# GRU, top-2 expert layer, causal convolution and second expert layer, with residuals

A Trainium2 kernel in raw Bass, and a series of changes to it. Each change is traced through the code, then its result is given.

The sequence of 256 time steps is cut into eight chunks of 32 steps, and the engines run them as a pipeline: in chunk c the GRU works on c, the first expert layer on c - 1, and the convolution with the second expert layer on c - 2. Two extra passes, with `gru=False`, drain the pipeline, and there the first expert layer spreads its units over four PSUM banks. TensorE does the matmuls and transposes into eight one-bank PSUM tensors, ScalarE the sigmoids, tanh and copies, VectorE the scans, transposes, ranking and gating, GpSimd keeps the hidden states, and the sync queue moves data to and from HBM. Every engine has its own instruction stream, and named semaphores with running counts order each write against the reads before and after it.

## The inputs

The reference program's inputs, by name, type and shape:

~~~text
x: float32 [4, 256, 256]
cond_2048: float32 [4, 256]
L0_cond_W_ih: float32 [256, 768]
L0_cond_W_hh: float32 [256, 768]
L0_cond_b_ih: float32 [768]
L0_cond_b_hh: float32 [768]
L0_ffn_router_w: float32 [256, 8]
L0_ffn_gate_up_w: float32 [8, 256, 256]
L0_ffn_down_w: float32 [8, 128, 256]
L0_ffn_shared_gate_w: float32 [256, 128]
L0_ffn_shared_up_w: float32 [256, 128]
L0_ffn_shared_down_w: float32 [128, 256]
L1_cond_b: float32 [256]
L1_ffn_router_w: float32 [8, 256]
L1_ffn_down_w: float32 [8, 16, 256]
L1_ffn_up_w: float32 [8, 256, 16]
~~~

## The kernel

This version passes the check below.

~~~python
from contextlib import ExitStack
import concourse.bass as bass
from concourse import mybir
F32 = mybir.dt.float32
ALU = mybir.AluOpType
ACT = mybir.ActivationFunctionType
AX = mybir.AxisListType
P = 128
B = 4
D = 256
T = 256
HALVES = D // P
STEPS = P // B
CHUNKS = T // STEPS
G3 = 3 * D
HB = HALVES * B
QUADS = 4
QF = P // QUADS
BLOCK = HALVES * QF
E0, I0 = 8, 128
E1, I1 = 8, 16
UNITS = E0 + 1
TAPS = 4
CARRY = (TAPS - 1) * B
def build(nc, x_c, small_d, bias_d, w_ih_d, w_hh_d, r0_d, gu_d, dn_d, sg_d, su_d, sd_d, r1_d, d1_d, u1_d, out_c):
    with ExitStack() as ctx:
        def sb(name, shape, dt=F32):
            return ctx.enter_context(nc.sbuf_tensor(name, shape, dt))
        def bank(name, shape):
            return ctx.enter_context(nc.psum_tensor(name, shape, F32))
        def sem(name):
            return ctx.enter_context(nc.semaphore(name))
        w_ih = sb("w_ih", [P, HALVES, G3])
        w_hh = sb("w_hh", [P, HALVES, G3])
        gate_up = sb("gate_up", [P, UNITS, HALVES, 2 * I0])
        down = sb("down", [P, UNITS, D])
        router0 = sb("router0", [P, HALVES, E0])
        proj1 = sb("proj1", [P, HALVES, E1 * I1 + E1])
        up1 = sb("up1", [P, D])
        ident = sb("ident", [P, P])
        ones = sb("ones", [P, HALVES, P])
        z_bias_rows = sb("z_bias_rows", [1, 2, D])
        z_bias = sb("z_bias", [1, D])
        r_bias = sb("r_bias", [P, HALVES])
        small = sb("small", [P, HALVES, B + 5])
        cond = small[:, :, 0:B]
        b_in, b_hn, conv_b, b_ir, b_hr = (small[:, :, B + i] for i in range(5))
        table_warm = sb("table_warm", [P, 1])
        before = sb("before", [P, E0, E0])
        hid = [sb(f"hid{i}", [P, 3 * HB + 2]) for i in range(2)]
        turned_r = sb("turned_r", [P, BLOCK])
        r_arg = sb("r_arg", [P, HALVES, B])
        z_rows = sb("z_rows", [P, BLOCK])
        cand_mul = sb("cand_mul", [P, 4 * HB])
        cand_in = sb("cand_in", [P, (STEPS - 1) * 4 * HB + 4 * BLOCK])
        cand_out = sb("cand_out", [P, 4 * HB])
        upd_mul = sb("upd_mul", [P, 3 * BLOCK])
        gi_z = sb("gi_z", [P, D])
        gi_r = sb("gi_r", [P, HALVES, STEPS, B])
        hist = sb("hist", [P, HALVES, P])
        moe0_x = sb("moe0_x", [P, HALVES, P])
        x_pre = sb("x_pre", [P, HALVES, P])
        x_res = sb("x_res", [P, HALVES, P])
        x1 = sb("x1", [P, HALVES, CARRY + P])
        logits0 = sb("logits0", [P, E0])
        sig0 = sb("sig0", [P, E0])
        pairs = sb("pairs", [P, E0, 2, E0])
        rank = sb("rank", [P, E0])
        probs = sb("probs", [P, E0])
        sig_gate = sb("sig_gate", [P, I0])
        act_gate = sb("act_gate", [P, I0])
        hidden0 = [sb(f"hidden0_{i}", [P, I0]) for i in range(2)]
        hidden0_c = [sb(f"hidden0_c_{i}", [P, P]) for i in range(2)]
        y = sb("y", [P, HALVES, P])
        hx1 = sb("hx1", [P, E1 * I1 + E1])
        top1 = sb("top1", [P, 1])
        neg_top1 = sb("neg_top1", [P, 1])
        sig_up = sb("sig_up", [P, E1])
        sig_dn = sb("sig_dn", [P, E1])
        expd = sb("expd", [P, E1])
        total = sb("total", [P, 1])
        chosen = sb("chosen", [P, E1])
        gate1 = sb("gate1", [P, E1])
        sig_hx = sb("sig_hx", [P, E1 * I1])
        act1 = sb("act1", [P, E1 * I1])
        gated1 = sb("gated1", [P, E1 * I1])
        gated1_c = sb("gated1_c", [P, P])
        out_sb = sb("out_sb", [P, HALVES, P])
        ps_r = bank("ps_r", [P, 512])
        ps_hn = bank("ps_hn", [P, 512])
        ps_z = bank("ps_z", [P, 512])
        ps_gi = bank("ps_gi", [P, 512])
        ps_gu = bank("ps_gu", [P, 512])
        ps_t = bank("ps_t", [P, 512])
        ps_moe0 = bank("ps_moe0", [P, 512])
        ps_moe1 = bank("ps_moe1", [P, 512])
        loaded_gru = sem("loaded_gru")
        loaded_in = sem("loaded_in")
        loaded_small = sem("loaded_small")
        loaded_moe = sem("loaded_moe")
        pool_const = sem("pool_const")
        cleared = sem("cleared")
        biases_ready = sem("biases_ready")
        masks_ready = sem("masks_ready")
        x_pre_loaded = sem("x_pre_loaded")
        x_res_loaded = sem("x_res_loaded")
        stored = sem("stored")
        h_ready = sem("h_ready")
        r_summed = sem("r_summed")
        hn_summed = sem("hn_summed")
        z_summed = sem("z_summed")
        r_turned = sem("r_turned")
        r_arg_ready = sem("r_arg_ready")
        z_rows_ready = sem("z_rows_ready")
        cand_parts = sem("cand_parts")
        arg_ready = sem("arg_ready")
        upd_parts = sem("upd_parts")
        hist_kept = sem("hist_kept")
        gi_used = sem("gi_used")
        gi_summed = sem("gi_summed")
        gi_z_ready = sem("gi_z_ready")
        gi_r_ready = sem("gi_r_ready")
        in_summed = sem("in_summed")
        in_ready = sem("in_ready")
        moe0_x_ready = sem("moe0_x_ready")
        logits0_summed = sem("logits0_summed")
        logits0_ready = sem("logits0_ready")
        sig0_ready = sem("sig0_ready")
        rank0_step = sem("rank0_step")
        gu_summed = sem("gu_summed")
        sig_gate_ready = sem("sig_gate_ready")
        act_gate_ready = sem("act_gate_ready")
        hidden0_ready = sem("hidden0_ready")
        hidden0_turned = sem("hidden0_turned")
        hidden0_c_ready = sem("hidden0_c_ready")
        down_summed = sem("down_summed")
        x1_ready = sem("x1_ready")
        conv_step = sem("conv_step")
        proj1_summed = sem("proj1_summed")
        hx1_ready = sem("hx1_ready")
        top1_ready = sem("top1_ready")
        exp_ready = sem("exp_ready")
        rank1_step = sem("rank1_step")
        soft_step = sem("soft_step")
        sig_hx_ready = sem("sig_hx_ready")
        act1_ready = sem("act1_ready")
        gated1_ready = sem("gated1_ready")
        gated1_turned = sem("gated1_turned")
        gated1_c_ready = sem("gated1_c_ready")
        moe1_summed = sem("moe1_summed")
        out_ready = sem("out_ready")
        carried = sem("carried")
        WARM_UPS = 5
        SMALL_LOADS, MOE_LOADS = 2, 9
        CLEARS, BIASES, POOL_CONSTS = 10, 2 + HALVES, 5
        CONV_OPS = HALVES * TAPS
        TAIL_BANKS = 4
        RANK_OPS = 4
        RANK1_OPS = 3
        SOFT_OPS = 6
        def gate_cols(w, k, gate, quad):
            cols = w[:, k, gate * D:(gate + 1) * D] if k is not None else w[:, gate * D:(gate + 1) * D]
            return cols.rearrange("p (c q f) -> p c q f", c=HALVES, q=QUADS)[:, :, quad, :]
        def gate_out(ps, quad):
            return ps[QF * quad:QF * quad + B, 0:BLOCK].rearrange("p (c f) -> p c f", c=HALVES)
        def slot(buf, slots, i):
            return buf.rearrange("p (b c n) -> p c b n", c=HALVES, n=slots)[:, :, :, i]
        def hid_cols(i, k=None):
            h = slot(hid[i % 2][:, 2:2 + 3 * HB], 3, 0)
            return h if k is None else h[:, k, :]
        def turned_slot(buf, slots, i):
            return buf.rearrange("p (f c n) -> p c f n", c=HALVES, n=slots)[:, :, :, i]
        def halves_of(block):
            return block.rearrange("p (c f) -> p c f", c=HALVES)
        def step_slots(i, half):
            steps = cand_in[:, 0:STEPS * 4 * HB].rearrange("p (s b c n) -> p s b c n", s=STEPS, b=B, c=HALVES)
            return steps[:, :, :, half, i]
        def runs_after(n, least):
            return not isinstance(n, int) or n >= least
        FIRST_LOOP, LAST_LOOP = 2, CHUNKS - 2
        def iterations(eng, run):
            run(0, gru=True, pre=True, moe0=False, moe1=False)
            run(1, gru=True, pre=True, moe0=True, moe1=False)
            with eng.Fori(FIRST_LOOP, LAST_LOOP + 1) as c:
                run(c, gru=True, pre=True, moe0=True, moe1=True)
            run(CHUNKS - 1, gru=True, pre=False, moe0=True, moe1=True)
            run(CHUNKS, gru=False, pre=False, moe0=True, moe1=True)
            run(CHUNKS + 1, gru=False, pre=False, moe0=False, moe1=True)
        def turn_at(gru):
            return 3 if gru else 8
        def down_at(gru):
            return 5 if gru else 11
        TAIL_STEPS = 3 * (UNITS - 1) + down_at(False) + 1
        def gu_bank(u, gru):
            return ps_gu if gru else (ps_gu, ps_z, ps_r, ps_hn)[u % TAIL_BANKS]
        def moe1_step(s, moe0, gru):
            return s - 6 if moe0 and not gru else s
        def turned_bank(u, gru):
            return ps_t if gru or u % 2 == 0 else ps_gi
        def rank0_at(gru):
            return 2 if gru else 1
        def unit_of(s, at):
            u, rest = divmod(s - at, 3)
            return u if rest == 0 and 0 <= u < UNITS else None
        block = ctx.enter_context(nc.Block())
        @block.sync
        def _(sp):
            sp.dma_start(small[:, :, :], small_d).then_inc(loaded_small, 16)
            sp.dma_start(z_bias_rows[:, :, :], bias_d).then_inc(loaded_small, 16)
            sp.dma_start(x_pre[:, :, :], x_c[0].rearrange("p (c t) -> p c t", c=HALVES)).then_inc(x_pre_loaded, 16)
            sp.dma_start(w_ih[:, :, :], w_ih_d).then_inc(loaded_in, 16)
            sp.dma_start(w_hh[:, :, :], w_hh_d).then_inc(loaded_gru, 16)
            def run(c, gru, pre, moe0, moe1):
                if pre:
                    sp.wait_ge(in_summed, c + 1)
                    sp.dma_start(x_pre[:, :, :], x_c[c + 1].rearrange("p (c t) -> p c t", c=HALVES))\
                      .then_inc(x_pre_loaded, 16)
                if isinstance(c, int) and c == 0:
                    sp.dma_start(gate_up[:, 1:UNITS, :, :], gu_d).then_inc(loaded_moe, 16)
                    sp.dma_start(down[:, 1:UNITS, :], dn_d).then_inc(loaded_moe, 16)
                    sp.dma_start(router0[:, :, :], r0_d).then_inc(loaded_moe, 16)
                    sp.dma_start(gate_up[:, 0, :, 0:I0], sg_d).then_inc(loaded_moe, 16)
                    sp.dma_start(gate_up[:, 0, :, I0:2 * I0], su_d).then_inc(loaded_moe, 16)
                    sp.dma_start(down[:, 0, :], sd_d).then_inc(loaded_moe, 16)
                    sp.dma_start(proj1[:, :, 0:E1 * I1], d1_d).then_inc(loaded_moe, 16)
                    sp.dma_start(proj1[:, :, E1 * I1:E1 * I1 + E1], r1_d).then_inc(loaded_moe, 16)
                    sp.dma_start(up1[:, :], u1_d).then_inc(loaded_moe, 16)
                if moe0:
                    if runs_after(c, 2):
                        sp.wait_ge(x1_ready, c - 1)
                    sp.dma_start(x_res[:, :, :], x_c[c - 1].rearrange("p (c t) -> p c t", c=HALVES))\
                      .then_inc(x_res_loaded, 16)
                if moe1:
                    sp.wait_ge(out_ready, c - 1)
                    sp.dma_start(out_c[c - 2].rearrange("p (c t) -> p c t", c=HALVES), out_sb[:, :, :])\
                      .then_inc(stored, 16)
            iterations(sp, run)
            sp.wait_ge(stored, 16 * CHUNKS)
        @block.gpsimd
        def _(pool):
            nc.gpsimd.memset(ident[:, :], 0.0).then_inc(pool_const, 1)
            nc.gpsimd.memset(before[:, :, :], 1.0).then_inc(pool_const, 1)
            nc.gpsimd.memset(ones[:, :, :], 1.0).then_inc(pool_const, 1)
            pool.wait_ge(pool_const, 3)
            nc.gpsimd.affine_select(out=ident[:, :], in_=ident[:, :], compare_op=ALU.not_equal, fill=1.0, base=0,
                                    pattern=[[-1, P]], channel_multiplier=1).then_inc(pool_const, 1)
            nc.gpsimd.affine_select(out=before[:, :, :], in_=before[:, :, :], compare_op=ALU.is_gt, fill=0.0, base=0,
                                    pattern=[[1, E0], [-1, E0]], channel_multiplier=0).then_inc(pool_const, 1)
            def run(c, gru, pre, moe0, moe1):
                if not gru:
                    return
                for s in range(STEPS):
                    pool.wait_ge(h_ready, STEPS * c + s + 2)
                    nc.gpsimd.tensor_tensor(hist[:, :, B * s:B * s + B], hid_cols(s + 1), ones[:, :, 0:B], ALU.mult)\
                      .then_inc(hist_kept, 1)
                if isinstance(c, int) and c == CHUNKS - 1:
                    return
                if runs_after(c, 1):
                    pool.wait_ge(gu_summed, UNITS * c)
                pool.wait_ge(hist_kept, STEPS * (c + 1))
                nc.gpsimd.tensor_tensor(moe0_x[:, :, :], hist[:, :, :], ones[:, :, :], ALU.mult)\
                  .then_inc(moe0_x_ready, 1)
                pool.wait_ge(moe0_x_ready, c + 1)
            iterations(pool, run)
        @block.scalar
        def _(act):
            def copy_gi_z(q):
                act.wait_ge(gi_summed, q + 1)
                if runs_after(q, 1):
                    act.wait_ge(gi_used, q)
                nc.scalar.activation(gi_z[:, :], ps_gi[:, 0:D], ACT.Copy).then_inc(gi_z_ready, 1)
            def place_gi_r(q):
                for half in range(HALVES):
                    nc.scalar.activation(
                        gi_r[:, half, :, :],
                        ps_gi[:, D + half * P:D + (half + 1) * P].rearrange("p (s b) -> p s b", b=B),
                        ACT.Identity, bias=r_bias[:, half:half + 1]).then_inc(gi_r_ready, 1)
            def place_in(q):
                act.wait_ge(in_summed, q + 1)
                for half in range(HALVES):
                    nc.scalar.activation(step_slots(2, half),
                                         ps_moe1[:, half * P:(half + 1) * P].rearrange("p (s b) -> p s b", b=B),
                                         ACT.Identity, bias=b_in[:, half:half + 1]).then_inc(in_ready, 1)
            act.wait_ge(biases_ready, BIASES)
            nc.scalar.activation(table_warm[:, :], b_in[:, 0:1], ACT.Sigmoid)
            copy_gi_z(0)
            place_gi_r(0)
            place_in(0)
            def gru_step(c, s):
                n = STEPS * c + s
                act.wait_ge(r_arg_ready, n + 1)
                nc.scalar.activation(slot(cand_mul[:, :], 4, 2), r_arg[:, :, :], ACT.Sigmoid).then_inc(cand_parts, 1)
                act.wait_ge(z_summed, n + 1)
                nc.scalar.activation(z_rows[:, :], ps_z[:, 0:BLOCK], ACT.Sigmoid).then_inc(z_rows_ready, 1)
                act.wait_ge(arg_ready, n + 1)
                four_in = cand_out[:, :].rearrange("p (j four) -> p j four", four=4)[:, :, 2:4]
                trip_out = hid[s % 2][:, 2:2 + 3 * HB].rearrange("p (j three) -> p j three", three=3)[:, :, 1:3]
                nc.scalar.activation(trip_out, four_in, ACT.Tanh, scale=-1.0).then_inc(upd_parts, 1)
            def run(c, gru, pre, moe0, moe1):
                for s in range(STEPS if gru else TAIL_STEPS):
                    if gru:
                        gru_step(c, s)
                    if moe0:
                        q = c - 1
                        if s == rank0_at(gru):
                            act.wait_ge(logits0_ready, q + 1)
                            nc.scalar.activation(sig0[:, :], logits0[:, :], ACT.Sigmoid).then_inc(sig0_ready, 1)
                        u = unit_of(s, 1)
                        if u is not None:
                            n = UNITS * q + u
                            act.wait_ge(gu_summed, n + 1)
                            if u == 0:
                                if runs_after(q, 1):
                                    act.wait_ge(hidden0_ready, n)
                                nc.scalar.activation(sig_gate[:, :], gu_bank(u, gru)[:, 0:I0], ACT.Sigmoid)\
                                  .then_inc(sig_gate_ready, 1)
                            else:
                                act.wait_ge(hidden0_ready, n)
                                if u == 1:
                                    act.wait_ge(rank0_step, RANK_OPS * (q + 1))
                                nc.scalar.activation(sig_gate[:, :], gu_bank(u, gru)[:, 0:I0], ACT.Sigmoid,
                                                     scale=probs[:, u - 1:u]).then_inc(sig_gate_ready, 1)
                        u = unit_of(s, turn_at(gru))
                        if u is not None:
                            n = UNITS * q + u
                            act.wait_ge(hidden0_turned, n + 1)
                            free = n if gru or u == 0 else n - 1
                            if runs_after(free, 1):
                                act.wait_ge(down_summed, free)
                            nc.scalar.activation(hidden0_c[u % 2][:, :], turned_bank(u, gru)[:, 0:P], ACT.Copy)\
                              .then_inc(hidden0_c_ready, 1)
                    if moe1:
                        q = c - 2
                        step = moe1_step(s, moe0, gru)
                        if step == 13:
                            act.wait_ge(top1_ready, 2 * (q + 1))
                            nc.scalar.activation(sig_up[:, :], hx1[:, E1 * I1:E1 * I1 + E1], ACT.Sigmoid,
                                                 bias=neg_top1[:, 0:1]).then_inc(exp_ready, 1)
                            nc.scalar.activation(sig_dn[:, :], hx1[:, E1 * I1:E1 * I1 + E1], ACT.Sigmoid,
                                                 bias=top1[:, 0:1], scale=-1.0).then_inc(exp_ready, 1)
                            nc.scalar.activation(sig_hx[:, :], hx1[:, 0:E1 * I1], ACT.Sigmoid).then_inc(sig_hx_ready, 1)
                        if step == 19:
                            act.wait_ge(gated1_turned, q + 1)
                            nc.scalar.activation(gated1_c[:, :], ps_moe1[:, D:D + P], ACT.Copy).then_inc(gated1_c_ready, 1)
                    if pre:
                        if s == STEPS - 2:
                            copy_gi_z(c + 1)
                        if s == STEPS - 1:
                            place_gi_r(c + 1)
                            place_in(c + 1)
            iterations(act, run)
        @block.vector
        def _(dve):
            for part in (ps_r[:, 0:BLOCK], ps_hn[:, 0:BLOCK], ps_z[:, 0:BLOCK], cand_mul[:, :], upd_mul[:, 0:3 * HB], hid[0][:, :], hid[1][:, :], x1[:, :, 0:CARRY]):
                nc.vector.memset(part, 0.0).then_inc(cleared, 1)
            for half in range(HALVES):
                nc.vector.memset(step_slots(3, half), 0.0).then_inc(cleared, 1)
            dve.wait_ge(loaded_small, 16 * SMALL_LOADS)
            nc.vector.tensor_tensor(z_bias[:, :], z_bias_rows[:, 0, :], z_bias_rows[:, 1, :], ALU.add)\
              .then_inc(biases_ready, 1)
            nc.vector.tensor_tensor(r_bias[:, :], b_ir, b_hr, ALU.add).then_inc(biases_ready, 1)
            dve.wait_ge(cleared, CLEARS)
            nc.vector.memset(slot(cand_mul[:, :], 4, 1), 1.0).then_inc(masks_ready, 1)
            nc.vector.memset(slot(cand_mul[:, :], 4, 3), -1.0).then_inc(masks_ready, 1)
            nc.vector.memset(slot(upd_mul[:, 0:3 * HB], 3, 1), 1.0).then_inc(masks_ready, 1)
            nc.vector.tensor_copy(hid_cols(0), cond).then_inc(h_ready, 1)
            for half in range(HALVES):
                nc.vector.tensor_copy(step_slots(0, half), b_hn[:, half:half + 1, None].to_broadcast([P, STEPS, B]))\
                  .then_inc(biases_ready, 1)
            dve.wait_ge(biases_ready, BIASES)
            dve.wait_ge(masks_ready, 3)
            dve.wait_ge(pool_const, POOL_CONSTS)
            def turn_rh(c, n, s):
                dve.wait_ge(r_summed, n + 1)
                nc.vector.transpose(turned_r[:, :], ps_r[:, 0:BLOCK]).then_inc(r_turned, 1)
                if s == 0:
                    dve.wait_ge(gi_r_ready, HALVES * (c + 1))
                dve.wait_ge(r_turned, n + 1)
                nc.vector.tensor_tensor(r_arg[:, :, :], halves_of(turned_r[:, :])[:, :, 0:B], gi_r[:, :, s, :], ALU.add)\
                  .then_inc(r_arg_ready, 1)
                dve.wait_ge(hn_summed, n + 1)
                nc.vector.transpose(turned_slot(cand_in[:, 4 * HB * s:4 * HB * s + 4 * BLOCK], 4, 1),
                                    halves_of(ps_hn[:, 0:BLOCK])).then_inc(cand_parts, 1)
            def candidate(c, n, s):
                dve.wait_ge(cand_parts, 2 * (n + 1))
                if s == 0:
                    dve.wait_ge(in_ready, HALVES * (c + 1))
                nc.vector.tensor_tensor_scan(cand_out[:, :], cand_mul[:, :], cand_in[:, 4 * HB * s:4 * HB * (s + 1)],
                                             0.0, ALU.mult, ALU.add).then_inc(arg_ready, 1)
            def turn_z(n):
                dve.wait_ge(z_rows_ready, n + 1)
                nc.vector.transpose(turned_slot(upd_mul[:, :], 3, 2), halves_of(z_rows[:, :])).then_inc(upd_parts, 1)
            def update(n, s):
                dve.wait_ge(upd_parts, 2 * (n + 1))
                if runs_after(n, 2):
                    dve.wait_ge(hist_kept, n - 1)
                nc.vector.tensor_tensor_scan(hid[(s + 1) % 2][:, 0:3 * HB], upd_mul[:, 0:3 * HB],
                                             hid[s % 2][:, 2:2 + 3 * HB], 0.0, ALU.mult, ALU.add).then_inc(h_ready, 1)
            def compare(values, which, op):
                at_j = values[:, None, :].to_broadcast([P, E0, E0])
                at_e = values[:, :, None].to_broadcast([P, E0, E0])
                return nc.vector.tensor_tensor(pairs[:, :, which, :], at_j, at_e, op)
            def unit_hidden(q, u, gru):
                n = UNITS * q + u
                ps_unit = gu_bank(u, gru)
                dve.wait_ge(sig_gate_ready, n + 1)
                if u == 0:
                    nc.vector.tensor_tensor(act_gate[:, :], ps_unit[:, 0:I0], sig_gate[:, :], ALU.mult)\
                      .then_inc(act_gate_ready, 1)
                else:
                    nc.vector.scalar_tensor_tensor(act_gate[:, :], ps_unit[:, 0:I0], probs[:, u - 1:u], sig_gate[:, :],
                                                   ALU.mult, ALU.mult).then_inc(act_gate_ready, 1)
                dve.wait_ge(act_gate_ready, n + 1)
                turned_units = n if gru or u == 0 else n - 1
                if runs_after(turned_units, 1):
                    dve.wait_ge(hidden0_turned, turned_units)
                if u == 0:
                    nc.vector.tensor_tensor(hidden0[u % 2][:, :], ps_unit[:, I0:2 * I0], act_gate[:, :], ALU.mult)\
                      .then_inc(hidden0_ready, 1)
                else:
                    nc.vector.scalar_tensor_tensor(hidden0[u % 2][:, :], ps_unit[:, I0:2 * I0], probs[:, u - 1:u],
                                                   act_gate[:, :], ALU.mult, ALU.mult).then_inc(hidden0_ready, 1)
            def moe0_part(q, s, gru):
                if s == rank0_at(gru):
                    dve.wait_ge(logits0_summed, q + 1)
                    nc.vector.tensor_copy(logits0[:, :], ps_t[:, 0:E0]).then_inc(logits0_ready, 1)
                if s == rank0_at(gru) + 1:
                    dve.wait_ge(logits0_ready, q + 1)
                    compare(logits0, 0, ALU.is_gt)
                    compare(logits0, 1, ALU.is_equal).then_inc(rank0_step, 1)
                    dve.wait_ge(rank0_step, RANK_OPS * q + 1)
                    nc.vector.tensor_tensor(pairs[:, :, 1, :], pairs[:, :, 1, :], before[:, :, :], ALU.mult)\
                      .then_inc(rank0_step, 1)
                if s == rank0_at(gru) + 2:
                    dve.wait_ge(rank0_step, RANK_OPS * q + 2)
                    nc.vector.tensor_reduce(rank[:, :], pairs[:, :, :, :], AX.XY, ALU.add).then_inc(rank0_step, 1)
                    dve.wait_ge(rank0_step, RANK_OPS * q + 3)
                    dve.wait_ge(sig0_ready, q + 1)
                    nc.vector.scalar_tensor_tensor(probs[:, :], rank[:, :], 1.5, sig0[:, :], ALU.is_lt, ALU.mult)\
                      .then_inc(rank0_step, 1)
                u = unit_of(s, 2)
                if u is not None:
                    unit_hidden(q, u, gru)
                if s == (STEPS - 2 if gru else TAIL_STEPS - 1):
                    dve.wait_ge(down_summed, UNITS * (q + 1))
                    dve.wait_ge(x_res_loaded, 16 * (q + 1))
                    if runs_after(q, 1):
                        dve.wait_ge(carried, q)
                    nc.vector.tensor_tensor(x1[:, :, CARRY:CARRY + P],
                                            ps_moe0[:, 0:D].rearrange("p (c t) -> p c t", c=HALVES), x_res[:, :, :],
                                            ALU.add).then_inc(x1_ready, 1)
            def conv(q, tap):
                for half in range(HALVES):
                    src = x1[:, half, B * tap:B * tap + P]
                    w = cond[:, half, tap:tap + 1]
                    if tap == 0:
                        if runs_after(q, 1):
                            dve.wait_ge(proj1_summed, q)
                        nc.vector.tensor_scalar(y[:, half, :], src, w, conv_b[:, half:half + 1], ALU.mult, ALU.add)\
                          .then_inc(conv_step, 1)
                    else:
                        dve.wait_ge(conv_step, CONV_OPS * q + HALVES * (tap - 1) + half + 1)
                        nc.vector.scalar_tensor_tensor(y[:, half, :], src, w, y[:, half, :], ALU.mult, ALU.add)\
                          .then_inc(conv_step, 1)
            def moe1_part(q, s):
                if s == 0:
                    dve.wait_ge(x1_ready, q + 1)
                if s in (0, 1, 6, 7):
                    conv(q, (0, 1, 6, 7).index(s))
                logits = hx1[:, E1 * I1:E1 * I1 + E1]
                if s == 12:
                    dve.wait_ge(proj1_summed, q + 1)
                    nc.vector.tensor_copy(hx1[:, :], ps_moe1[:, 0:E1 * I1 + E1]).then_inc(hx1_ready, 1)
                    dve.wait_ge(hx1_ready, q + 1)
                    nc.vector.tensor_reduce(top1[:, :], logits, AX.X, ALU.max).then_inc(top1_ready, 1)
                    compare(logits, 0, ALU.is_gt)
                    dve.wait_ge(top1_ready, 2 * q + 1)
                    nc.vector.tensor_scalar(neg_top1[:, :], top1[:, :], -1.0, None, ALU.mult).then_inc(top1_ready, 1)
                if s == 13:
                    compare(logits, 1, ALU.is_equal).then_inc(rank1_step, 1)
                    dve.wait_ge(rank1_step, RANK1_OPS * q + 1)
                    nc.vector.tensor_tensor(pairs[:, :, 1, :], pairs[:, :, 1, :], before[:, :, :], ALU.mult)\
                      .then_inc(rank1_step, 1)
                if s == 15:
                    dve.wait_ge(exp_ready, 2 * (q + 1))
                    nc.vector.reciprocal(sig_dn[:, :], sig_dn[:, :]).then_inc(soft_step, 1)
                    dve.wait_ge(rank1_step, RANK1_OPS * q + 2)
                    nc.vector.tensor_reduce(rank[:, :], pairs[:, :, :, :], AX.XY, ALU.add).then_inc(rank1_step, 1)
                    dve.wait_ge(soft_step, SOFT_OPS * q + 1)
                    nc.vector.tensor_tensor(expd[:, :], sig_up[:, :], sig_dn[:, :], ALU.mult).then_inc(soft_step, 1)
                    dve.wait_ge(soft_step, SOFT_OPS * q + 2)
                    nc.vector.tensor_reduce(total[:, :], expd[:, :], AX.X, ALU.add).then_inc(soft_step, 1)
                    dve.wait_ge(rank1_step, RANK1_OPS * (q + 1))
                    nc.vector.scalar_tensor_tensor(chosen[:, :], rank[:, :], 1.5, expd[:, :], ALU.is_lt, ALU.mult)\
                      .then_inc(soft_step, 1)
                if s == 16:
                    dve.wait_ge(soft_step, SOFT_OPS * q + 3)
                    nc.vector.reciprocal(total[:, :], total[:, :]).then_inc(soft_step, 1)
                    dve.wait_ge(sig_hx_ready, q + 1)
                    nc.vector.tensor_tensor(act1[:, :], hx1[:, 0:E1 * I1], sig_hx[:, :], ALU.mult)\
                      .then_inc(act1_ready, 1)
                    dve.wait_ge(soft_step, SOFT_OPS * q + 5)
                    nc.vector.tensor_scalar(gate1[:, :], chosen[:, :], total[:, 0:1], None, ALU.mult)\
                      .then_inc(soft_step, 1)
                if s == 18:
                    dve.wait_ge(act1_ready, q + 1)
                    dve.wait_ge(soft_step, SOFT_OPS * (q + 1))
                    nc.vector.tensor_tensor(gated1[:, :].rearrange("p (e i) -> p e i", e=E1),
                                            act1[:, :].rearrange("p (e i) -> p e i", e=E1),
                                            gate1[:, :, None].to_broadcast([P, E1, I1]), ALU.mult)\
                      .then_inc(gated1_ready, 1)
                if s == 24:
                    dve.wait_ge(moe1_summed, q + 1)
                    if runs_after(q, 1):
                        dve.wait_ge(stored, 16 * q)
                    nc.vector.tensor_tensor(out_sb[:, :, :], ps_moe1[:, 0:D].rearrange("p (c t) -> p c t", c=HALVES),
                                            x1[:, :, CARRY:CARRY + P], ALU.add).then_inc(out_ready, 1)
                if s == 25:
                    nc.vector.tensor_copy(x1[:, :, 0:CARRY], x1[:, :, P:P + CARRY]).then_inc(carried, 1)
            def run(c, gru, pre, moe0, moe1):
                for s in range(STEPS if gru else TAIL_STEPS):
                    if gru:
                        n = STEPS * c + s
                        turn_rh(c, n, s)
                        candidate(c, n, s)
                        turn_z(n)
                        update(n, s)
                    if moe0:
                        moe0_part(c - 1, s, gru)
                    if moe1:
                        moe1_part(c - 2, moe1_step(s, moe0, gru))
            iterations(dve, run)
        @block.tensor
        def _(pe):
            def input_z(q, s):
                n = STEPS * q + s
                if s == 0:
                    pe.wait_ge(gi_z_ready, q + 1)
                if runs_after(n, 1):
                    pe.wait_ge(z_rows_ready, n)
                for quad in range(QUADS):
                    last = nc.tensor.matmul(gate_out(ps_z, quad), ident[:, B * s:B * s + B],
                                            gate_cols(gi_z, None, 0, quad), start=True, stop=False,
                                            skip_group_check=True)
                if s == STEPS - 1:
                    last.then_inc(gi_used, 1)
            def gru_step(c, s):
                n = STEPS * c + s
                pe.wait_ge(h_ready, n + 1)
                for ps, gate, summed in ((ps_r, 0, r_summed), (ps_hn, 2, hn_summed), (ps_z, 1, z_summed)):
                    for k in range(HALVES):
                        for quad in range(QUADS):
                            last = nc.tensor.matmul(gate_out(ps, quad), hid_cols(s, k), gate_cols(w_hh, k, gate, quad),
                                                    start=(gate != 1 and k == 0), stop=(k == HALVES - 1),
                                                    skip_group_check=True)
                    last.then_inc(summed, 1)
            COLS = D // P
            PRE_PARTS = COLS + HALVES * COLS + HALVES * HALVES
            def pre_rz(q, j):
                if j == 0:
                    if runs_after(q, 1):
                        pe.wait_ge(gi_z_ready, q)
                        pe.wait_ge(gi_r_ready, HALVES * q)
                if j == COLS:
                    pe.wait_ge(x_pre_loaded, 16 * (q + 1))
                k, col = j // COLS - 1, j % COLS
                if k < 0:
                    nc.tensor.matmul(ps_gi[:, P * col:P * (col + 1)], ones[0:1, 0, :], z_bias[0:1, P * col:P * (col + 1)],
                                     start=(col == 0), stop=False, skip_group_check=True)
                elif k < HALVES:
                    nc.tensor.matmul(ps_gi[:, P * col:P * (col + 1)], x_pre[:, k, :],
                                     w_ih[:, k, D + P * col:D + P * (col + 1)], start=False, stop=(k == HALVES - 1),
                                     skip_group_check=True)
                else:
                    half, k = divmod(j - COLS - HALVES * COLS, HALVES)
                    last = nc.tensor.matmul(ps_gi[:, D + half * P:D + (half + 1) * P],
                                            w_ih[:, k, half * P:(half + 1) * P], x_pre[:, k, :], start=False,
                                            stop=(k == HALVES - 1), skip_group_check=True)
                if j == PRE_PARTS - 1:
                    last.then_inc(gi_summed, 1)
            def pre_in(q, j, moe1_done):
                half, k = j // HALVES, j % HALVES
                if j == 0:
                    if runs_after(q, 1):
                        pe.wait_ge(in_ready, HALVES * q)
                    if moe1_done is not None:
                        pe.wait_ge(out_ready, moe1_done)
                last = nc.tensor.matmul(ps_moe1[:, half * P:(half + 1) * P],
                                        w_ih[:, k, 2 * D + half * P:2 * D + (half + 1) * P], x_pre[:, k, :],
                                        start=(j == 0), stop=(k == HALVES - 1), skip_group_check=True)
                if j == 2 * HALVES - 1:
                    last.then_inc(in_summed, 1)
            def moe0_logits(q, x):
                if runs_after(q, 1):
                    pe.wait_ge(hidden0_c_ready, UNITS * q)
                for k in range(HALVES):
                    last = nc.tensor.matmul(ps_t[:, 0:E0], x[:, k, :], router0[:, k, :], start=(k == 0),
                                            stop=(k == HALVES - 1))
                last.then_inc(logits0_summed, 1)
            def moe0_part(q, s, gru):
                x = moe0_x if gru else hist
                if s == 0 and gru:
                    pe.wait_ge(moe0_x_ready, q + 1)
                elif s == 0:
                    pe.wait_ge(hist_kept, T)
                    moe0_logits(q, x)
                u = unit_of(s, 0)
                if u is not None:
                    n = UNITS * q + u - (0 if gru else TAIL_BANKS - 1)
                    if runs_after(n, 1):
                        pe.wait_ge(hidden0_ready, n)
                    nc.tensor.matmul(gu_bank(u, gru)[:, 0:2 * I0], x[:, 0, :], gate_up[:, u, 0, :], start=True,
                                     stop=False)
                u = unit_of(s, 1)
                if u is not None:
                    last = nc.tensor.matmul(gu_bank(u, gru)[:, 0:2 * I0], x[:, 1, :], gate_up[:, u, 1, :],
                                            start=False, stop=True)
                    last.then_inc(gu_summed, 1)
                if s == 2 and gru:
                    moe0_logits(q, x)
                u = unit_of(s, turn_at(gru))
                if u is not None:
                    n = UNITS * q + u
                    pe.wait_ge(hidden0_ready, n + 1)
                    if u == 0:
                        pe.wait_ge(logits0_ready, q + 1)
                    else:
                        pe.wait_ge(hidden0_c_ready, n if gru else n - 1)
                    nc.tensor.transpose(turned_bank(u, gru)[:, 0:P], hidden0[u % 2][:, :], ident[:, :]).then_inc(hidden0_turned, 1)
                u = unit_of(s, down_at(gru))
                if u is not None:
                    n = UNITS * q + u
                    pe.wait_ge(hidden0_c_ready, n + 1)
                    if u == 0 and runs_after(q, 1):
                        pe.wait_ge(x1_ready, q)
                    for half in range(HALVES):
                        last = nc.tensor.matmul(ps_moe0[:, half * P:(half + 1) * P],
                                                down[:, u, half * P:(half + 1) * P], hidden0_c[u % 2][:, :],
                                                start=(u == 0 and half == 0), stop=(u == UNITS - 1),
                                                skip_group_check=True)
                    last.then_inc(down_summed, 1)
            def moe1_part(q, s):
                if s in (8, 10):
                    k = (8, 10).index(s)
                    if k == 0:
                        pe.wait_ge(conv_step, CONV_OPS * (q + 1))
                        placed = min(q + 3, CHUNKS) if isinstance(q, int) else q + 3
                        pe.wait_ge(in_ready, HALVES * placed)
                        if runs_after(q, 1):
                            pe.wait_ge(out_ready, q)
                    last = nc.tensor.matmul(ps_moe1[:, 0:E1 * I1 + E1], y[:, k, :], proj1[:, k, :], start=(k == 0),
                                            stop=(k == HALVES - 1))
                    if k == HALVES - 1:
                        last.then_inc(proj1_summed, 1)
                if s == 19:
                    pe.wait_ge(gated1_ready, q + 1)
                    pe.wait_ge(hx1_ready, q + 1)
                    nc.tensor.transpose(ps_moe1[:, D:D + P], gated1[:, :], ident[:, :]).then_inc(gated1_turned, 1)
                if s in (20, 22):
                    half = (20, 22).index(s)
                    if half == 0:
                        pe.wait_ge(gated1_c_ready, q + 1)
                    last = nc.tensor.matmul(ps_moe1[:, half * P:(half + 1) * P], up1[:, half * P:(half + 1) * P],
                                            gated1_c[:, :], start=(half == 0), stop=True, skip_group_check=True)
                    if half == HALVES - 1:
                        last.then_inc(moe1_summed, 1)
            RZ_AT = (1, 2, 4, 5, 7, 11, 13, 14, 16, 17)
            IN_AT = (27, 27, 28, 28)
            def pre_part(q, s, moe1_done):
                for j, at in enumerate(RZ_AT):
                    if at == s:
                        pre_rz(q, j)
                for j, at in enumerate(IN_AT):
                    if at == s:
                        pre_in(q, j, moe1_done)
            LONE_WARM_UPS = {7: 6, 18: 7}
            def keep_warm():
                nc.tensor.matmul(ps_gu[:, 0:D], ident[:, :], ones[:, :, :], start=True, stop=True)
            def run(c, gru, pre, moe0, moe1):
                if isinstance(c, int) and c == 1:
                    pe.wait_ge(loaded_moe, 16 * MOE_LOADS)
                for s in range(STEPS if gru else TAIL_STEPS):
                    if gru:
                        gru_step(c, s)
                    if moe0:
                        moe0_part(c - 1, s, gru)
                    if moe1:
                        moe1_part(c - 2, moe1_step(s, moe0, gru))
                    if pre:
                        pre_part(c + 1, s, c - 1 if moe1 else None)
                    if gru and s not in IN_AT and (s >= STEPS - 2 or not moe0):
                        keep_warm()
                    if not moe0 and not gru and s in LONE_WARM_UPS:
                        for _ in range(LONE_WARM_UPS[s]):
                            keep_warm()
                    if gru and s < STEPS - 1:
                        input_z(c, s + 1)
                    elif pre:
                        input_z(c + 1, 0)
            pe.wait_ge(pool_const, POOL_CONSTS)
            for _ in range(WARM_UPS):
                keep_warm()
            pe.wait_ge(biases_ready, BIASES)
            pe.wait_ge(cleared, CLEARS)
            for j in range(COLS):
                pre_rz(0, j)
            pe.wait_ge(loaded_in, 16)
            for j in range(COLS, PRE_PARTS):
                pre_rz(0, j)
            for j in range(2 * HALVES):
                pre_in(0, j, None)
            input_z(0, 0)
            pe.wait_ge(loaded_gru, 16)
            iterations(pe, run)
def kernel(x, cond_2048, L0_cond_W_ih, L0_cond_W_hh, L0_cond_b_ih, L0_cond_b_hh, L0_ffn_router_w, L0_ffn_gate_up_w,
           L0_ffn_down_w, L0_ffn_shared_gate_w, L0_ffn_shared_up_w, L0_ffn_shared_down_w, L1_cond_b, L1_ffn_router_w,
           L1_ffn_down_w, L1_ffn_up_w):
    import numpy as np
    import concourse.bacc as bacc
    from concourse.bass_utils import run_bass_kernel_spmd
    def halves(w):
        w = np.asarray(w)
        return w.reshape((HALVES, P) + w.shape[1:]).swapaxes(0, 1)
    chunked = np.asarray(x).reshape(B, CHUNKS, STEPS, HALVES, P).transpose(1, 4, 3, 2, 0)
    arrays = {
        "x_c": chunked.reshape(CHUNKS, P, D),
        "small": np.concatenate([halves(np.asarray(cond_2048).T)] + [
            halves(np.asarray(v))[:, :, None]
            for v in (L0_cond_b_ih[2 * D:], L0_cond_b_hh[2 * D:], L1_cond_b, L0_cond_b_ih[:D], L0_cond_b_hh[:D])], axis=2),
        "bias": np.stack([np.asarray(L0_cond_b_ih)[D:2 * D], np.asarray(L0_cond_b_hh)[D:2 * D]])[None],
        "w_ih": halves(L0_cond_W_ih),
        "w_hh": halves(L0_cond_W_hh),
        "r0": halves(L0_ffn_router_w),
        "gu": np.asarray(L0_ffn_gate_up_w).reshape(E0, HALVES, P, 2 * I0).transpose(2, 0, 1, 3),
        "dn": np.asarray(L0_ffn_down_w).transpose(1, 0, 2),
        "sg": halves(L0_ffn_shared_gate_w),
        "su": halves(L0_ffn_shared_up_w),
        "sd": np.asarray(L0_ffn_shared_down_w),
        "r1": halves(np.asarray(L1_ffn_router_w).T),
        "d1": halves(np.asarray(L1_ffn_down_w).transpose(2, 0, 1).reshape(D, E1 * I1)),
        "u1": np.asarray(L1_ffn_up_w).transpose(0, 2, 1).reshape(E1 * I1, D),
    }
    arrays = {f"in_{name}": np.ascontiguousarray(a) for name, a in arrays.items()}
    nc = bacc.Bacc("TRN2", target_bir_lowering=False, num_devices=1)
    args = [nc.dram_tensor(name, a.shape, mybir.dt.from_np(a.dtype), kind="ExternalInput").ap()
            for name, a in arrays.items()]
    out = nc.dram_tensor("out_c", (CHUNKS, P, D), F32, kind="ExternalOutput").ap()
    build(nc, *args, out)
    got = run_bass_kernel_spmd(nc, [arrays], core_ids=[0]).results[0]["out_c"]
    return got.reshape(CHUNKS, P, HALVES, STEPS, B).transpose(4, 0, 3, 2, 1).reshape(B, T, D)
~~~

## The check

Each version is built for the chip and then run in the instruction-level simulator with its race detector on. The run must end, and the outputs must be finite and agree with the reference within bounds. A version can fail by a data race (a PSUM bank conflict among them), a semaphore race, a deadlock, NaN or inf, wrong values, a read of memory that it has not written, or a refusal by the build. The simulator fills memory that was never written with NaN and refuses most reads of bytes that still belong to an earlier tile.

## Change 1, to the kernel above

~~~diff
--- before.py
+++ after.py
@@ -67,7 +67,7 @@
         pairs = sb("pairs", [P, E0, 2, E0])
         rank = sb("rank", [P, E0])
         probs = sb("probs", [P, E0])
-        sig_gate = sb("sig_gate", [P, I0])
+        sig_gate = [sb(f"sig_gate{i}", [P, I0]) for i in range(2)]
         act_gate = sb("act_gate", [P, I0])
         hidden0 = [sb(f"hidden0_{i}", [P, I0]) for i in range(2)]
         hidden0_c = [sb(f"hidden0_c_{i}", [P, P]) for i in range(2)]
@@ -187,14 +187,14 @@
             run(CHUNKS, gru=False, pre=False, moe0=True, moe1=True)
             run(CHUNKS + 1, gru=False, pre=False, moe0=False, moe1=True)
         def turn_at(gru):
-            return 3 if gru else 8
+            return 3 if gru else 5
         def down_at(gru):
-            return 5 if gru else 11
+            return 5 if gru else 8
         TAIL_STEPS = 3 * (UNITS - 1) + down_at(False) + 1
         def gu_bank(u, gru):
             return ps_gu if gru else (ps_gu, ps_z, ps_r, ps_hn)[u % TAIL_BANKS]
         def moe1_step(s, moe0, gru):
-            return s - 6 if moe0 and not gru else s
+            return s - 9 if moe0 and not gru else s
         def turned_bank(u, gru):
             return ps_t if gru or u % 2 == 0 else ps_gi
         def rank0_at(gru):
@@ -309,16 +309,16 @@
                         if u is not None:
                             n = UNITS * q + u
                             act.wait_ge(gu_summed, n + 1)
+                            left = n if gru or u == 0 else n - 1
+                            if runs_after(left, 1):
+                                act.wait_ge(hidden0_ready, left)
                             if u == 0:
-                                if runs_after(q, 1):
-                                    act.wait_ge(hidden0_ready, n)
-                                nc.scalar.activation(sig_gate[:, :], gu_bank(u, gru)[:, 0:I0], ACT.Sigmoid)\
+                                nc.scalar.activation(sig_gate[u % 2][:, :], gu_bank(u, gru)[:, 0:I0], ACT.Sigmoid)\
                                   .then_inc(sig_gate_ready, 1)
                             else:
-                                act.wait_ge(hidden0_ready, n)
                                 if u == 1:
                                     act.wait_ge(rank0_step, RANK_OPS * (q + 1))
-                                nc.scalar.activation(sig_gate[:, :], gu_bank(u, gru)[:, 0:I0], ACT.Sigmoid,
+                                nc.scalar.activation(sig_gate[u % 2][:, :], gu_bank(u, gru)[:, 0:I0], ACT.Sigmoid,
                                                      scale=probs[:, u - 1:u]).then_inc(sig_gate_ready, 1)
                         u = unit_of(s, turn_at(gru))
                         if u is not None:
@@ -405,10 +405,10 @@
                 ps_unit = gu_bank(u, gru)
                 dve.wait_ge(sig_gate_ready, n + 1)
                 if u == 0:
-                    nc.vector.tensor_tensor(act_gate[:, :], ps_unit[:, 0:I0], sig_gate[:, :], ALU.mult)\
+                    nc.vector.tensor_tensor(act_gate[:, :], ps_unit[:, 0:I0], sig_gate[u % 2][:, :], ALU.mult)\
                       .then_inc(act_gate_ready, 1)
                 else:
-                    nc.vector.scalar_tensor_tensor(act_gate[:, :], ps_unit[:, 0:I0], probs[:, u - 1:u], sig_gate[:, :],
+                    nc.vector.scalar_tensor_tensor(act_gate[:, :], ps_unit[:, 0:I0], probs[:, u - 1:u], sig_gate[u % 2][:, :],
                                                    ALU.mult, ALU.mult).then_inc(act_gate_ready, 1)
                 dve.wait_ge(act_gate_ready, n + 1)
                 turned_units = n if gru or u == 0 else n - 1
@@ -490,10 +490,10 @@
                     nc.vector.tensor_tensor(expd[:, :], sig_up[:, :], sig_dn[:, :], ALU.mult).then_inc(soft_step, 1)
                     dve.wait_ge(soft_step, SOFT_OPS * q + 2)
                     nc.vector.tensor_reduce(total[:, :], expd[:, :], AX.X, ALU.add).then_inc(soft_step, 1)
+                if s == 16:
                     dve.wait_ge(rank1_step, RANK1_OPS * (q + 1))
                     nc.vector.scalar_tensor_tensor(chosen[:, :], rank[:, :], 1.5, expd[:, :], ALU.is_lt, ALU.mult)\
                       .then_inc(soft_step, 1)
-                if s == 16:
                     dve.wait_ge(soft_step, SOFT_OPS * q + 3)
                     nc.vector.reciprocal(total[:, :], total[:, :]).then_inc(soft_step, 1)
                     dve.wait_ge(sig_hx_ready, q + 1)
@@ -674,8 +674,8 @@
                     if at == s:
                         pre_in(q, j, moe1_done)
             LONE_WARM_UPS = {7: 6, 18: 7}
-            def keep_warm():
-                nc.tensor.matmul(ps_gu[:, 0:D], ident[:, :], ones[:, :, :], start=True, stop=True)
+            def keep_warm(blocks=2, bank=ps_gu):
+                nc.tensor.matmul(bank[:, 0:P * blocks], ident[:, :], ones[:, 0:blocks, :], start=True, stop=True)
             def run(c, gru, pre, moe0, moe1):
                 if isinstance(c, int) and c == 1:
                     pe.wait_ge(loaded_moe, 16 * MOE_LOADS)
@@ -688,8 +688,11 @@
                         moe1_part(c - 2, moe1_step(s, moe0, gru))
                     if pre:
                         pre_part(c + 1, s, c - 1 if moe1 else None)
-                    if gru and s not in IN_AT and (s >= STEPS - 2 or not moe0):
+                    if gru and (moe0 or s not in IN_AT) and (s >= STEPS - 2 or not moe0):
                         keep_warm()
+                    elif gru and not pre and (s in RZ_AT or s in IN_AT):
+                        pe.wait_ge(gi_r_ready, HALVES * CHUNKS)
+                        keep_warm(1, ps_gi)
                     if not moe0 and not gru and s in LONE_WARM_UPS:
                         for _ in range(LONE_WARM_UPS[s]):
                             keep_warm()
~~~

The change double-buffers `sig_gate`, lowers the tail values of `turn_at` and `down_at`, delays the tail's `moe1_step` to `s - 9`, moves `chosen` to step 16, and adds warm-up matmuls into `ps_gi`. Two things are to be checked: whether each unit's write of the single `act_gate` follows the previous unit's read, and whether `TAIL_STEPS` still reaches every step `moe1_part` needs to raise `out_ready` and `carried`.

`unit_hidden` writes `act_gate` behind `dve.wait_ge(sig_gate_ready, n + 1)`, and the `hidden0` instruction reads it and raises `hidden0_ready`. In the tail q = 7 and n = 63 + u. With `left = n - 1`, unit 2's sigmoid (n = 65) waits for `hidden0_ready` 64, which unit 0 raises; unit 1's read raises 65. VectorE issues unit 1 at s = 5 and unit 2 at s = 8, and `moe1_step` is -4 to -1 there, so no other VectorE work or wait lies between. `act_gate_ready` 65 covers unit 1's write, not its read.

The Trainium skill's VectorE page lets an instruction that is not held start before the earlier one ends, so queue order is no wait. Unit 1 is covered, because its sigmoid waits for `rank0_step` 32, raised behind unit 0's read. Unit 2's write of `act_gate` races unit 1's read.

`TAIL_STEPS` is 3 × 8 + 8 + 1 = 33, so chunk 8 ends at step 32 - 9 = 23. Steps 24 and 25 never run for q = 6, and `carried` stays at 6 while s = 32 waits for 7. That second fault, a deadlock, lies behind the race at s = 8.

Verdict: it fails with a data race.

Result: the version failed with a data race.

~~~text
RaceCondition: Single-core race (core 0)
WRITE(act_gate) without proper synchronization with prior op READ(act_gate) which is DVE instruction #1889, but this WRITE is only synchronized with DVE instructions through #1888.
Prior Instruction I-3843 : DVE TensorScalarPtr wait:S[hidden0_turned]>=63 out=[dt.float32@hidden0_1_set:[[128, 128], [1, 128]]] in=[dt.float32@ps_z_set+128:[[512, 128], [1, 128]], dt.float32@probs_set:[[8, 128], [1, 1]], dt.float32@act_gate_set:[[128, 128], [1, 128]]] op0=AluOpType.mult reverse0=False op1=AluOpType.mult reverse1=False apply_transpose=False is_tensor_scalar_addr=False is_scalar_tensor_tensor=True is_tensor_tensor_scan=False negate_second_output=False  update:S[hidden0_ready]++1
[cut]
~~~

## Change 2, to the kernel above

~~~diff
--- before.py
+++ after.py
@@ -490,10 +490,10 @@
                     nc.vector.tensor_tensor(expd[:, :], sig_up[:, :], sig_dn[:, :], ALU.mult).then_inc(soft_step, 1)
                     dve.wait_ge(soft_step, SOFT_OPS * q + 2)
                     nc.vector.tensor_reduce(total[:, :], expd[:, :], AX.X, ALU.add).then_inc(soft_step, 1)
+                if s == 16:
                     dve.wait_ge(rank1_step, RANK1_OPS * (q + 1))
                     nc.vector.scalar_tensor_tensor(chosen[:, :], rank[:, :], 1.5, expd[:, :], ALU.is_lt, ALU.mult)\
                       .then_inc(soft_step, 1)
-                if s == 16:
                     dve.wait_ge(soft_step, SOFT_OPS * q + 3)
                     nc.vector.reciprocal(total[:, :], total[:, :]).then_inc(soft_step, 1)
                     dve.wait_ge(sig_hx_ready, q + 1)
@@ -674,8 +674,8 @@
                     if at == s:
                         pre_in(q, j, moe1_done)
             LONE_WARM_UPS = {7: 6, 18: 7}
-            def keep_warm():
-                nc.tensor.matmul(ps_gu[:, 0:D], ident[:, :], ones[:, :, :], start=True, stop=True)
+            def keep_warm(blocks=2, bank=ps_gu):
+                nc.tensor.matmul(bank[:, 0:P * blocks], ident[:, :], ones[:, 0:blocks, :], start=True, stop=True)
             def run(c, gru, pre, moe0, moe1):
                 if isinstance(c, int) and c == 1:
                     pe.wait_ge(loaded_moe, 16 * MOE_LOADS)
@@ -688,8 +688,11 @@
                         moe1_part(c - 2, moe1_step(s, moe0, gru))
                     if pre:
                         pre_part(c + 1, s, c - 1 if moe1 else None)
-                    if gru and s not in IN_AT and (s >= STEPS - 2 or not moe0):
+                    if gru and (moe0 or s not in IN_AT) and (s >= STEPS - 2 or not moe0):
                         keep_warm()
+                    elif gru and not pre and (s in RZ_AT or s in IN_AT):
+                        pe.wait_ge(gi_r_ready, HALVES * CHUNKS)
+                        keep_warm(1, ps_gi)
                     if not moe0 and not gru and s in LONE_WARM_UPS:
                         for _ in range(LONE_WARM_UPS[s]):
                             keep_warm()
~~~

The change moves the `chosen` instruction from step 15 to step 16 and, in the last recurrent chunk, adds one-block warm-up matmuls into `ps_gi` behind a wait on `gi_r_ready`. Two things are to be checked: whether the `soft_step` counts still name the instructions their waits need, and whether the wait on `gi_r_ready` is reachable and covers every ScalarE read of `ps_gi` before it is overwritten.

`soft_step` rises six times per chunk, all on VectorE: reciprocal of `sig_dn`, `expd`, `total`, `chosen`, reciprocal of `total`, `gate1`. `chosen` now opens step 16 and is still fourth. The wait for 6q + 3 names `total`, and 6q + 5 covers `chosen` and the second reciprocal. `chosen` reads `rank` behind `rank1_step` 3(q + 1), and `expd` behind step 15's wait for 6q + 2. Layer 0 writes `rank` at s = 4, or at s = 3 in the tail, where steps 15 and 16 fall at s = 21 and 22, so nothing overwrites it between them.

The new branch needs `gru` without `pre`: chunk 7, first at s = 1. `place_gi_r` adds 2 for each q from 0 to 7, reaching 16 in ScalarE's chunk 6. `gru_step(7, 1)` already waits for `h_ready` 226, raised behind VectorE's own wait for that 16, so no circle forms. `copy_gi_z(7)` was waited for by `input_z(7, 0)` through `gi_z_ready` 8; `place_gi_r(7)` is covered by the 16. Chunk 7 reads `ps_gi` no more, and the tail's copies wait for later transposes.

Verdict: it passes the check.

Result: the version passed the check.

## Change 3, on top of change 2

~~~diff
--- before.py
+++ after.py
@@ -67,8 +67,8 @@
         pairs = sb("pairs", [P, E0, 2, E0])
         rank = sb("rank", [P, E0])
         probs = sb("probs", [P, E0])
-        sig_gate = sb("sig_gate", [P, I0])
-        act_gate = sb("act_gate", [P, I0])
+        sig_gate = [sb(f"sig_gate{i}", [P, I0]) for i in range(2)]
+        act_gate = [sb(f"act_gate{i}", [P, I0]) for i in range(2)]
         hidden0 = [sb(f"hidden0_{i}", [P, I0]) for i in range(2)]
         hidden0_c = [sb(f"hidden0_c_{i}", [P, P]) for i in range(2)]
         y = sb("y", [P, HALVES, P])
@@ -187,9 +187,9 @@
             run(CHUNKS, gru=False, pre=False, moe0=True, moe1=True)
             run(CHUNKS + 1, gru=False, pre=False, moe0=False, moe1=True)
         def turn_at(gru):
-            return 3 if gru else 8
+            return 3 if gru else 5
         def down_at(gru):
-            return 5 if gru else 11
+            return 5 if gru else 8
         TAIL_STEPS = 3 * (UNITS - 1) + down_at(False) + 1
         def gu_bank(u, gru):
             return ps_gu if gru else (ps_gu, ps_z, ps_r, ps_hn)[u % TAIL_BANKS]
@@ -309,16 +309,16 @@
                         if u is not None:
                             n = UNITS * q + u
                             act.wait_ge(gu_summed, n + 1)
+                            left = n if gru or u == 0 else n - 1
+                            if runs_after(left, 1):
+                                act.wait_ge(hidden0_ready, left)
                             if u == 0:
-                                if runs_after(q, 1):
-                                    act.wait_ge(hidden0_ready, n)
-                                nc.scalar.activation(sig_gate[:, :], gu_bank(u, gru)[:, 0:I0], ACT.Sigmoid)\
+                                nc.scalar.activation(sig_gate[u % 2][:, :], gu_bank(u, gru)[:, 0:I0], ACT.Sigmoid)\
                                   .then_inc(sig_gate_ready, 1)
                             else:
-                                act.wait_ge(hidden0_ready, n)
                                 if u == 1:
                                     act.wait_ge(rank0_step, RANK_OPS * (q + 1))
-                                nc.scalar.activation(sig_gate[:, :], gu_bank(u, gru)[:, 0:I0], ACT.Sigmoid,
+                                nc.scalar.activation(sig_gate[u % 2][:, :], gu_bank(u, gru)[:, 0:I0], ACT.Sigmoid,
                                                      scale=probs[:, u - 1:u]).then_inc(sig_gate_ready, 1)
                         u = unit_of(s, turn_at(gru))
                         if u is not None:
@@ -405,21 +405,21 @@
                 ps_unit = gu_bank(u, gru)
                 dve.wait_ge(sig_gate_ready, n + 1)
                 if u == 0:
-                    nc.vector.tensor_tensor(act_gate[:, :], ps_unit[:, 0:I0], sig_gate[:, :], ALU.mult)\
+                    nc.vector.tensor_tensor(act_gate[u % 2][:, :], ps_unit[:, 0:I0], sig_gate[u % 2][:, :], ALU.mult)\
                       .then_inc(act_gate_ready, 1)
                 else:
-                    nc.vector.scalar_tensor_tensor(act_gate[:, :], ps_unit[:, 0:I0], probs[:, u - 1:u], sig_gate[:, :],
+                    nc.vector.scalar_tensor_tensor(act_gate[u % 2][:, :], ps_unit[:, 0:I0], probs[:, u - 1:u], sig_gate[u % 2][:, :],
                                                    ALU.mult, ALU.mult).then_inc(act_gate_ready, 1)
                 dve.wait_ge(act_gate_ready, n + 1)
                 turned_units = n if gru or u == 0 else n - 1
                 if runs_after(turned_units, 1):
                     dve.wait_ge(hidden0_turned, turned_units)
                 if u == 0:
-                    nc.vector.tensor_tensor(hidden0[u % 2][:, :], ps_unit[:, I0:2 * I0], act_gate[:, :], ALU.mult)\
+                    nc.vector.tensor_tensor(hidden0[u % 2][:, :], ps_unit[:, I0:2 * I0], act_gate[u % 2][:, :], ALU.mult)\
                       .then_inc(hidden0_ready, 1)
                 else:
                     nc.vector.scalar_tensor_tensor(hidden0[u % 2][:, :], ps_unit[:, I0:2 * I0], probs[:, u - 1:u],
-                                                   act_gate[:, :], ALU.mult, ALU.mult).then_inc(hidden0_ready, 1)
+                                                   act_gate[u % 2][:, :], ALU.mult, ALU.mult).then_inc(hidden0_ready, 1)
             def moe0_part(q, s, gru):
                 if s == rank0_at(gru):
                     dve.wait_ge(logits0_summed, q + 1)
~~~

The change gives `sig_gate` and `act_gate` two buffers each, relaxes the tail's wait on `hidden0_ready` before the sigmoid by one unit, and lowers the tail values of `turn_at` and `down_at`. Two things are to be checked: whether each `sig_gate` buffer is rewritten only after its unit two back was read, and whether the shorter `TAIL_STEPS` still contains every step that `moe1_part` must run.

Unit n's sigmoid writes `sig_gate[u % 2]`. In the tail, units 1 to 8 wait for `hidden0_ready` at `left = n - 1`, the increment of unit n - 2. That unit's `hidden0` instruction stands behind `dve.wait_ge(act_gate_ready, n + 1)` for its own `act_gate` write, the instruction that read `sig_gate`, so the buffer is free. Unit 1's count, 63, covers the whole previous chunk; unit 0 and all recurrent chunks wait for n, which covers unit 8 and unit 0 sharing buffer 0. The same counts, passed on by `sig_gate_ready`, put each `act_gate` buffer's write after the read two units back. Tail units u and u - 1 lie in different banks of `gu_bank`.

`TAIL_STEPS` is 24 + 8 + 1 = 33. Chunk 8 runs steps -6 to 26 and chunk 9 runs 0 to 32. Step 25 raises `carried` to 7 at s = 31, before s = 32 waits for it. Unit 8's down matmuls fall at s = 32. TensorE issues unit u's transpose before unit u - 1's down matmuls, and ScalarE's copy of unit u needs only those of u - 2, so no circle forms.

Verdict: it passes the check.

Result: the version passed the check.

## Change 4, to the kernel above

~~~diff
--- before.py
+++ after.py
@@ -210,21 +210,20 @@
             sp.dma_start(x_pre[:, :, :], x_c[0].rearrange("p (c t) -> p c t", c=HALVES)).then_inc(x_pre_loaded, 16)
             sp.dma_start(w_ih[:, :, :], w_ih_d).then_inc(loaded_in, 16)
             sp.dma_start(w_hh[:, :, :], w_hh_d).then_inc(loaded_gru, 16)
+            sp.dma_start(gate_up[:, 1:UNITS, :, :], gu_d).then_inc(loaded_moe, 16)
+            sp.dma_start(down[:, 1:UNITS, :], dn_d).then_inc(loaded_moe, 16)
+            sp.dma_start(router0[:, :, :], r0_d).then_inc(loaded_moe, 16)
+            sp.dma_start(gate_up[:, 0, :, 0:I0], sg_d).then_inc(loaded_moe, 16)
+            sp.dma_start(gate_up[:, 0, :, I0:2 * I0], su_d).then_inc(loaded_moe, 16)
+            sp.dma_start(down[:, 0, :], sd_d).then_inc(loaded_moe, 16)
+            sp.dma_start(proj1[:, :, 0:E1 * I1], d1_d).then_inc(loaded_moe, 16)
+            sp.dma_start(proj1[:, :, E1 * I1:E1 * I1 + E1], r1_d).then_inc(loaded_moe, 16)
+            sp.dma_start(up1[:, :], u1_d).then_inc(loaded_moe, 16)
             def run(c, gru, pre, moe0, moe1):
                 if pre:
                     sp.wait_ge(in_summed, c + 1)
                     sp.dma_start(x_pre[:, :, :], x_c[c + 1].rearrange("p (c t) -> p c t", c=HALVES))\
                       .then_inc(x_pre_loaded, 16)
-                if isinstance(c, int) and c == 0:
-                    sp.dma_start(gate_up[:, 1:UNITS, :, :], gu_d).then_inc(loaded_moe, 16)
-                    sp.dma_start(down[:, 1:UNITS, :], dn_d).then_inc(loaded_moe, 16)
-                    sp.dma_start(router0[:, :, :], r0_d).then_inc(loaded_moe, 16)
-                    sp.dma_start(gate_up[:, 0, :, 0:I0], sg_d).then_inc(loaded_moe, 16)
-                    sp.dma_start(gate_up[:, 0, :, I0:2 * I0], su_d).then_inc(loaded_moe, 16)
-                    sp.dma_start(down[:, 0, :], sd_d).then_inc(loaded_moe, 16)
-                    sp.dma_start(proj1[:, :, 0:E1 * I1], d1_d).then_inc(loaded_moe, 16)
-                    sp.dma_start(proj1[:, :, E1 * I1:E1 * I1 + E1], r1_d).then_inc(loaded_moe, 16)
-                    sp.dma_start(up1[:, :], u1_d).then_inc(loaded_moe, 16)
                 if moe0:
                     if runs_after(c, 2):
                         sp.wait_ge(x1_ready, c - 1)
~~~

The change moves the nine loads counted by `loaded_moe` from the first call of `run` on the sync queue to the prologue, ahead of the wait on `in_summed`. Two things are to be checked: whether every read of `gate_up`, `down`, `router0`, `proj1` and `up1` comes after the full `loaded_moe` count, and whether the reload of `x_pre` still follows the last read of its earlier contents.

TensorE alone reads the five tensors: `gate_up`, `router0` and `down` in `moe0_part`, `proj1` and `up1` in `moe1_part`. The first `moe0_part` runs in chunk 1 and the first `moe1_part` in chunk 2. `run` opens chunk 1 with `pe.wait_ge(loaded_moe, 16 * MOE_LOADS)`, which is 144. Nine loads add 9 × 16 = 144, so the wait passes only when all nine are complete. Their destinations are disjoint slices that no other instruction writes, so starting earlier overwrites nothing. Every read follows the full count.

`x_pre` is read by `pre_rz` and then `pre_in`, whose last matmul raises `in_summed`. The Trainium skill's TensorE page says matmuls complete in program order, so count c + 1 covers all reads for chunk c. The reload keeps `sp.wait_ge(in_summed, c + 1)` in `run`.

The nine starts ahead of it carry no wait, so the sync queue reaches it. `in_summed` 1 needs `loaded_small`, `x_pre_loaded` and `loaded_in`, whose loads are issued before the nine, and never `loaded_moe`. The reload then raises `x_pre_loaded` to 32, which `pre_rz` waits for at s = 4.

Verdict: it passes the check.

Result: the version passed the check.

## Change 5, on top of change 3

~~~diff
--- before.py
+++ after.py
@@ -68,7 +68,7 @@
         rank = sb("rank", [P, E0])
         probs = sb("probs", [P, E0])
         sig_gate = [sb(f"sig_gate{i}", [P, I0]) for i in range(2)]
-        act_gate = [sb(f"act_gate{i}", [P, I0]) for i in range(2)]
+        act_gate = sb("act_gate", [P, I0])
         hidden0 = [sb(f"hidden0_{i}", [P, I0]) for i in range(2)]
         hidden0_c = [sb(f"hidden0_c_{i}", [P, P]) for i in range(2)]
         y = sb("y", [P, HALVES, P])
@@ -405,21 +405,21 @@
                 ps_unit = gu_bank(u, gru)
                 dve.wait_ge(sig_gate_ready, n + 1)
                 if u == 0:
-                    nc.vector.tensor_tensor(act_gate[u % 2][:, :], ps_unit[:, 0:I0], sig_gate[u % 2][:, :], ALU.mult)\
+                    nc.vector.tensor_tensor(act_gate[:, :], ps_unit[:, 0:I0], sig_gate[u % 2][:, :], ALU.mult)\
                       .then_inc(act_gate_ready, 1)
                 else:
-                    nc.vector.scalar_tensor_tensor(act_gate[u % 2][:, :], ps_unit[:, 0:I0], probs[:, u - 1:u], sig_gate[u % 2][:, :],
+                    nc.vector.scalar_tensor_tensor(act_gate[:, :], ps_unit[:, 0:I0], probs[:, u - 1:u], sig_gate[u % 2][:, :],
                                                    ALU.mult, ALU.mult).then_inc(act_gate_ready, 1)
                 dve.wait_ge(act_gate_ready, n + 1)
                 turned_units = n if gru or u == 0 else n - 1
                 if runs_after(turned_units, 1):
                     dve.wait_ge(hidden0_turned, turned_units)
                 if u == 0:
-                    nc.vector.tensor_tensor(hidden0[u % 2][:, :], ps_unit[:, I0:2 * I0], act_gate[u % 2][:, :], ALU.mult)\
+                    nc.vector.tensor_tensor(hidden0[u % 2][:, :], ps_unit[:, I0:2 * I0], act_gate[:, :], ALU.mult)\
                       .then_inc(hidden0_ready, 1)
                 else:
                     nc.vector.scalar_tensor_tensor(hidden0[u % 2][:, :], ps_unit[:, I0:2 * I0], probs[:, u - 1:u],
-                                                   act_gate[u % 2][:, :], ALU.mult, ALU.mult).then_inc(hidden0_ready, 1)
+                                                   act_gate[:, :], ALU.mult, ALU.mult).then_inc(hidden0_ready, 1)
             def moe0_part(q, s, gru):
                 if s == rank0_at(gru):
                     dve.wait_ge(logits0_summed, q + 1)
~~~

The change replaces the two `act_gate` buffers with one, leaving `sig_gate` double-buffered and the tail's waits as they were. Two things are to be checked: whether a tail unit's write of `act_gate` is ordered after the previous unit's `hidden0` instruction has read it, and whether the wait on `act_gate_ready` still orders each unit's own write before its read.

`unit_hidden` writes the one `act_gate` behind `dve.wait_ge(sig_gate_ready, n + 1)` and reads it in the `hidden0` instruction, which raises `hidden0_ready`. In the tail n = 63 + u, and units 1 to 8 use `left = n - 1` before the sigmoid. Unit 1 is covered by its sigmoid's wait for `rank0_step` 32, raised behind unit 0's read. Unit 2 is covered too: at s = 7 the second convolution tap waits for `conv_step` 49 and 50, raised by instructions issued at s = 6, behind unit 1's read at s = 5.

Unit 3 (n = 66) has neither. Its sigmoid waits for `hidden0_ready` 65, which is unit 1's increment; unit 2's read raises 66. Unit 2 runs at s = 8 and unit 3 at s = 11, and `moe1_step` is 2, 3 and 4 at s = 8 to 10, where `moe1_part` issues nothing on VectorE.

`act_gate_ready` rises once per unit, so the wait for n + 1 still orders each unit's own write before its read. For unit 2 it stops at the write and says nothing of the read. Unit 3 overwrites `act_gate` with no wait covering that read, a data race.

Verdict: it fails with a data race.

Result: the version failed with a data race.

~~~text
RaceCondition: Single-core race (core 0)
WRITE(act_gate) without proper synchronization with prior op READ(act_gate) which is DVE instruction #1895, but this WRITE is only synchronized with DVE instructions through #1894.
Prior Instruction I-3857 : DVE TensorScalarPtr wait:S[hidden0_turned]>=64 out=[dt.float32@hidden0_0_set:[[128, 128], [1, 128]]] in=[dt.float32@ps_r_set+128:[[512, 128], [1, 128]], dt.float32@probs_set+1:[[8, 128], [1, 1]], dt.float32@act_gate_set:[[128, 128], [1, 128]]] op0=AluOpType.mult reverse0=False op1=AluOpType.mult reverse1=False apply_transpose=False is_tensor_scalar_addr=False is_scalar_tensor_tensor=True is_tensor_tensor_scan=False negate_second_output=False  update:S[hidden0_ready]++1
[cut]
~~~

## Change 6, on top of change 3

~~~diff
--- before.py
+++ after.py
@@ -334,11 +334,11 @@
                         step = moe1_step(s, moe0, gru)
                         if step == 13:
                             act.wait_ge(top1_ready, 2 * (q + 1))
-                            nc.scalar.activation(sig_up[:, :], hx1[:, E1 * I1:E1 * I1 + E1], ACT.Sigmoid,
+                            nc.scalar.activation(sig_up[:, :], ps_moe1[:, E1 * I1:E1 * I1 + E1], ACT.Sigmoid,
                                                  bias=neg_top1[:, 0:1]).then_inc(exp_ready, 1)
-                            nc.scalar.activation(sig_dn[:, :], hx1[:, E1 * I1:E1 * I1 + E1], ACT.Sigmoid,
+                            nc.scalar.activation(sig_dn[:, :], ps_moe1[:, E1 * I1:E1 * I1 + E1], ACT.Sigmoid,
                                                  bias=top1[:, 0:1], scale=-1.0).then_inc(exp_ready, 1)
-                            nc.scalar.activation(sig_hx[:, :], hx1[:, 0:E1 * I1], ACT.Sigmoid).then_inc(sig_hx_ready, 1)
+                            nc.scalar.activation(sig_hx[:, :], ps_moe1[:, 0:E1 * I1], ACT.Sigmoid).then_inc(sig_hx_ready, 1)
                         if step == 19:
                             act.wait_ge(gated1_turned, q + 1)
                             nc.scalar.activation(gated1_c[:, :], ps_moe1[:, D:D + P], ACT.Copy).then_inc(gated1_c_ready, 1)
~~~

The change makes ScalarE's three sigmoids at step 13 read the router logits and projections directly from `ps_moe1` instead of from the copy in `hx1`. Two things are to be checked: whether the wait on `top1_ready` places these reads after the matmuls that raise `proj1_summed`, and whether every later TensorE write to `ps_moe1` waits until these reads have finished.

`ps_moe1[:, 0:136]` is filled by the `proj1` matmuls of steps 8 and 10, and the second raises `proj1_summed` to q + 1. VectorE's step 12 waits for that count, copies the columns to `hx1`, waits for `hx1_ready`, and only then raises `top1_ready` twice, with `top1` and `neg_top1`. ScalarE's wait for `2 * (q + 1)` therefore stands behind both matmuls and VectorE's copy. Columns 128 to 135 are the logits and 0 to 127 the projections, the same slices as in `hx1`.

TensorE's next write to `ps_moe1` is step 19's transpose into columns 256 to 383, behind `gated1_ready` q + 1. `gated1` waits for `act1_ready`, and `act1` for `sig_hx_ready` q + 1. `gated1` also waits for `soft_step` 6(q + 1), whose first instruction waits for `exp_ready` 2(q + 1). All three reads have then ended.

Steps 20 and 22 follow on the same queue, and `pre_in` waits for `out_ready`. VectorE's next read is step 24, behind `moe1_summed`, so the cross-engine bank collision that the Trainium skill's PSUM page calls an error cannot arise.

Verdict: it passes the check.

Result: the version passed the check.
